# A change to a kernel

A Trainium2 kernel in raw Bass. Each change is traced through the code before it is run; then its result is given, and at the end why.

## The inputs

From the reference program:

~~~python
kernel_name = 'mk_seq_postln_d2_jaxref_r8_a54be9'
~~~

The reference program's inputs, by name, type and shape:

~~~text
L0_attn_x: float32 [2, 512, 512]
L0_attn_wq: float32 [512, 4096]
L0_attn_wk: float32 [512, 1024]
L0_attn_wv: float32 [512, 1024]
L0_attn_wo: float32 [4096, 512]
L0_ffn_W_gate: float32 [1376, 512]
L0_ffn_W_up: float32 [1376, 512]
L0_ffn_W_down: float32 [512, 1376]
L1_attn_Wq: float32 [512, 512]
L1_attn_Wk: float32 [512, 128]
L1_attn_Wv: float32 [512, 128]
L1_attn_Wo: float32 [512, 512]
L1_ffn_weight: float32 [512, 512]
L1_ffn_lora_A: float32 [8, 512, 16]
L1_ffn_lora_B: float32 [8, 16, 512]
L1_ffn_gw1: float32 [32, 512]
L1_ffn_gb1: float32 [32]
L1_ffn_ln_gamma: float32 [32]
L1_ffn_ln_beta: float32 [32]
L1_ffn_gw2: float32 [8, 32]
L1_ffn_gb2: float32 [8]
~~~

## The kernel

This version passes the check below. Parts that the changes do not touch are left out, as marked.

~~~python
from contextlib import ExitStack
import math
import numpy as np
import concourse.bass as bass
from concourse import mybir
from concourse.alu_op_type import AluOpType as ALU
F32 = mybir.dt.float32
F32R = mybir.dt.float32r
BF16 = mybir.dt.bfloat16
ACT = mybir.ActivationFunctionType
P = 128
BATCH, SEQ, D = 2, 512, 512
TOK = BATCH * SEQ
TILES = TOK // P
SEQ_TILES = SEQ // P
KC = D // P
# ... lines 17 to 34 left out
UNIT_PIECES = 5
# ... lines 36 to 51 left out
def aligned(at):
    return -(-at // 32) * 32
def weights_done(pair, kind, g, h=0):
# ... lines 55 to 65 left out
        mm = pe.matmul(out, a, b, start=(n == 0), stop=(n == len(steps) - 1))
# ... lines 67 to 76 left out
        self.xT_at = at
# ... lines 78 to 103 left out
def attention0(nc, t, x_T, weight_stream, x_rows, cos_T, sin_T, masks, ident_in, feed_weights, psum):
    ctx = ExitStack()
    with ctx:
        def sb(name, shape, dt=F32):
            return ctx.enter_context(nc.sbuf_tensor(name, shape, dt))
        sem = lambda name: ctx.enter_context(nc.semaphore(name))
# ... lines 110 to 112 left out
        wo_hi, wo_lo = (sb(f"wo_{n}", [P, 2, GROUP0, D], F32R) for n in ("hi", "lo"))
        first_out = nc.alloc_sbuf_tensor_at("first_out", [P, GROUP0, D], F32, offset=wo_at + 4 * GROUP0 * D)
        first_v = nc.alloc_sbuf_tensor_at("first_v", [P, 2, D], F32, offset=wo_at + 4 * 3 * GROUP0 * D)
        qT_hi, qT_lo = (sb(f"qT_{n}", [P, 2, GROUP0, SEQ], F32R) for n in ("hi", "lo"))
        kT_hi, kT_lo = (sb(f"kT_{n}", [P, 2, SEQ], F32R) for n in ("hi", "lo"))
        v_hi, v_lo = (sb(f"v_{n}", [P, TILES, 2 * P], F32R) for n in ("hi", "lo"))
# ... lines 119 to 121 left out
        wq_hi, wq_lo = (sb(f"wq_{n}", [P, GROUP0, KC, P], F32R) for n in ("hi", "lo"))
        assert aligned(nc.sbuf_base) >= feed.early_end
        wk_hi, wk_lo = (sb(f"wk_{n}", [P, KC, P], F32R) for n in ("hi", "lo"))
        wv_hi, wv_lo = (sb(f"wv_{n}", [P, KC, 2, P], F32R) for n in ("hi", "lo"))
# ... lines 126 to 128 left out
        pT_hi, pT_lo = (sb(f"pT_{n}", [P, 2, GROUP0 * P], F32R) for n in ("hi", "lo"))
        oT_at = aligned(nc.sbuf_base)
        oT_hi, oT_lo = (sb(f"oT_{n}", [P, 2, GROUP0 * P], F32R) for n in ("hi", "lo"))
# ... lines 132 to 134 left out
        turned = sb("turned", [P, 2, SEQ])
# ... lines 136 to 141 left out
        inv_sum = sb("inv_sum", [P, 2, GROUP0])
        gate = sb("gate", [P, 2])
        rows, ident = t["rows"], t["ident"]
        ps_s, ps_a, ps_t = psum[0:2], psum[2:4], psum[4:6]
        ps_o, ps_y = psum[6], psum[7]
# ... lines 147 to 155 left out
        turned_done, sin_done, cos_done = sem("turned_done"), sem("sin_done"), sem("cos_done")
        roped, rope_hi, rope_lo = sem("roped"), sem("rope_hi"), sem("rope_lo")
        v_ready, v_hi_done, v_lo_done = sem("v_ready"), sem("v_hi_done"), sem("v_lo_done")
        scored, masked, max_done = sem("scored"), sem("masked"), sem("max_done")
        exp_done, inv_done, probs_done = sem("exp_done"), sem("inv_done"), sem("probs_done")
        pT_ready, pT_hi_done, pT_lo_done = sem("pT_ready"), sem("pT_hi_done"), sem("pT_lo_done")
# ... lines 162 to 241 left out
        def _(act):
# ... lines 243 to 268 left out
            def rope_high(i, a, first=False):
                u, piece = divmod(a, UNIT_PIECES)
# ... lines 271 to 273 left out
            def high_values(i, tile):
                act.wait_ge(v_ready, TILES * i + tile + 1)
                act.activation(v_hi[:, tile % TILES, :], ps_t[1][:, 0:2 * P], ACT.Copy).then_inc(v_hi_done, 1)
            def exps(i, s):
                act.wait_ge(max_done, SLOTS * i + s + 1)
                width = key_tiles(s % 4)[1] * P
# ... lines 280 to 389 left out
        def _(pool):
# ... lines 391 to 417 left out
            def normalise(i, s):
                width = key_tiles(s % 4)[1] * P
# ... lines 420 to 431 left out
        def _(dve):
# ... lines 433 to 452 left out
            def rope_low(i, a, first=False):
                u, piece = divmod(a, UNIT_PIECES)
                hi = kT_hi[:, u % 2, :] if piece == 0 else qT_hi[:, u % 2, piece - 1, :]
                lo = kT_lo[:, u % 2, :] if piece == 0 else qT_lo[:, u % 2, piece - 1, :]
                dve.wait_ge(rope_hi, PAIR_PIECES * i + a + 1)
                dve.tensor_tensor(lo, turned_at(a, first), hi.bitcast(F32), ALU.subtract).then_inc(rope_lo, 1)
            def low_values(i, tile):
                dve.wait_ge(v_hi_done, TILES * i + tile + 1)
                dve.tensor_tensor(v_lo[:, tile % TILES, :], ps_t[1][:, 0:2 * P],
                                  v_hi[:, tile % TILES, :].bitcast(F32), ALU.subtract).then_inc(v_lo_done, 1)
            def mask_rows(i, s):
                width = key_tiles(s % 4)[1] * P
# ... lines 465 to 478 left out
            def normalise(i, s):
                invert(i, s)
                dve.wait_ge(inv_done, SLOTS * i + s + 1)
                width = key_tiles(s % 4)[1] * P
# ... lines 483 to 600 left out
        def _(pe):
            def project(i, a, steps=(0, 3 * KC), arriving=False):
                u, piece = divmod(a, UNIT_PIECES)
# ... lines 604 to 611 left out
                for n in range(*steps):
# ... lines 613 to 615 left out
                    mm = pe.matmul(ps_a[a % 2][:, :], w[hi][:, k, :], part[:, k, cols], start=(n == 0),
# ... lines 617 to 628 left out
            def scores(i, s):
# ... lines 630 to 633 left out
                for pair in range(2):
                    if s >= 1:
                        pe.wait_ge(masked, GROUP0 * (SLOTS * i + s - 1) + 2 * pair + 2)
                    for h in (2 * pair, 2 * pair + 1):
# ... lines 638 to 640 left out
                        for n, (q, k) in enumerate(steps):
                            mm = pe.matmul(ps_s[pair][:, (h % 2) * 2 * P:((h % 2) * 2 + count) * P], q[:, u % 2, h, at],
                                           k[:, u % 2, keys], start=(n == 0), stop=(n == 2))
                    mm.then_inc(scored, 1)
            def turn_probs(i, s, last):
                pe.wait_ge(probs_done, GROUP0 * (SLOTS * i + s + 1))
                for kb in range(key_tiles(s % 4)[1]):
# ... lines 648 to 650 left out
                    for h in range(GROUP0):
                        mm = pe.transpose(ps_t[kb][:, h * P:(h + 1) * P], probs[:, s % 2, h, kb * P:(kb + 1) * P],
# ... lines 653 to 674 left out
            def turn_x(n):
                for k in range(KC):
                    mm = pe.transpose(psum[4 + n][:, k * P:(k + 1) * P], rows[:, SEQ_TILES + n, k * P:(k + 1) * P], ident[:, :])
# ... lines 678 to 743 left out
def layout0(inputs):
# ... lines 745 to 750 left out
    def add(pair, n):
# ... lines 752 to 760 left out
    for pair in range(PAIRS):
# ... lines 762 to 775 left out
class Norm:
    def __init__(self, ctx, nc, name, rows, ident, eps, eps_set, transposed=True):
        sb = lambda n, shape: ctx.enter_context(nc.sbuf_tensor(f"{name}_{n}", shape, F32))
        sem = lambda n: ctx.enter_context(nc.semaphore(f"{name}_{n}"))
        self.rows, self.ident = rows, ident
# ... lines 781 to 786 left out
        self.sqrt_done, self.inv_done, self.normed = sem("sqrt_done"), sem("inv_done"), sem("normed")
        if transposed:
            self.turned, self.hi_done, self.lo_done = sem("turned"), sem("hi_done"), sem("lo_done")
# ... lines 790 to 807 left out
    def turn(self, pe, t):
# ... lines 809 to 811 left out
        for k in range(KC):
            mm = pe.transpose(self.banks[t % 2][:, k * P:(k + 1) * P], self.rows[:, t, k * P:(k + 1) * P], self.ident[:, :])
# ... lines 814 to 818 left out
        at = slice(t * P, (t + 1) * P)
# ... lines 820 to 824 left out
class Ahead:
    def __init__(self, nc, at, weights_at, banks, sems):
        def put(name, shape, at, dt=F32):
            return nc.alloc_sbuf_tensor_at("a1_" + name, shape, dt, offset=at)
        self.at, self.weights_at, self.banks = at, weights_at, banks
        self.xT = put("xT", [P, KC, 2, TOK], at, F32R)
        self.xT_hi, self.xT_lo = self.xT[:, :, 0, :], self.xT[:, :, 1, :]
        width = D + 2 * D // 4
        self.w_hi = put("w_hi", [P, KC, width], weights_at, F32R)
        self.w_lo = put("w_lo", [P, KC, width], weights_at + 4 * KC * width, F32R)
        self.raw_at = weights_at + 8 * KC * width
# ... lines 836 to 848 left out
def feed_forward0(nc, t, weight_stream, w_qkv, cos_in, sin_in, mask_in, psum):
    ctx = ExitStack()
    with ctx:
        sem = lambda name: ctx.enter_context(nc.semaphore(name))
# ... lines 853 to 949 left out
        def _(pe):
# ... lines 951 to 972 left out
            def down(tile, some, done=None):
                at = slice(tile * P, (tile + 1) * P)
                for f in some:
                    for h, w in ((hT_hi, wd_hi), (hT_hi, wd_lo), (hT_lo, wd_hi)):
                        mm = pe.matmul(ps_y[tile % 2][:, :], h[:, f, at], w[:, f, :], start=(f == 0 and h is hT_hi and w is wd_hi),
# ... lines 978 to 1000 left out
HEADS1, KV1 = 32, 8
HD1 = D // HEADS1
GROUP1 = HEADS1 // KV1
SCALE1 = HD1 ** -0.5
PARTS = 3
PAIR_ROWS = 2 * HD1
STACK = PARTS * PAIR_ROWS
UNITS1 = KV1 * BATCH
SLOTS1 = UNITS1 * GROUP1
KVW = 2 * KV1 * HD1
GROUP_COLS = GROUP1 * HD1
# ... lines 1012 to 1015 left out
PIECES = 3
TURNED_AT = {0: (0, 0), 1: (1, 0), 3: (1, 3 * P), 2: (2, 0)}
TURNED_WIDTH = (SEQ, SEQ, 2 * P)
# ... lines 1019 to 1029 stand in the diff
PARTS_AFTER = {0: [], 1: [0], 2: [1], 3: [2], 4: [3, 4], 5: [5], 6: [6]}
PART_BANKS = (4, 5, 4, 5, 4, 5, 4, 7, 7, 7)
# ... lines 1032 to 1041 left out
AHEAD = 6
def attention1(nc, t, w_o, w_f1, lora_b_in, small_in, result, psum):
    ctx = ExitStack()
    with ctx:
        def sb(name, shape, dt=F32):
            return ctx.enter_context(nc.sbuf_tensor("a1_" + name, shape, dt))
        sem = lambda name: ctx.enter_context(nc.semaphore("a1_" + name))
        rows, ident = t["rows"], t["ident"]
        def over(name, shape, at, dt=F32):
            return nc.alloc_sbuf_tensor_at("f1_" + name, shape, dt, offset=at)
        ahead = t["next"]
        xT_at = ahead.at
        xT, xT_hi, xT_lo, w_hi, w_lo = ahead.xT, ahead.xT_hi, ahead.xT_lo, ahead.w_hi, ahead.w_lo
        assert aligned(nc.sbuf_base) == xT_at
        sb("xT_place", [P, KC, 2, TOK])
        qT_hi, qT_lo = (sb(f"qT_{n}", [P, KC, TOK], F32R) for n in ("hi", "lo"))
        kT_at = aligned(nc.sbuf_base)
        kT_hi, kT_lo = (sb(f"kT_{n}", [P, TOK], F32R) for n in ("hi", "lo"))
        stack_at = aligned(nc.sbuf_base)
        q_stack = sb("q_stack", [P, 2, 2, SEQ], F32R)
        k_stack = sb("k_stack", [P, 2, 2, SEQ], F32R)
        assert aligned(nc.sbuf_base) == ahead.weights_at
        sb("w_place", [P, 2, KC, D + KVW])
        wo_hi, wo_lo = w_hi[:, :, 0:D], w_lo[:, :, 0:D]
# ... lines 1066 to 1098 stand in the diff
        h = sb("h", [P, TILES, GATE_H])
        hT = sb("hT", [P, 2, P])
        taken = [by_at]
        def over_by(name, shape, dt=F32):
            at = taken[0]
            taken[0] = aligned(at + 4 * math.prod(shape[1:]))
            return over(name, shape, at, dt)
# ... lines 1106 to 1119 left out
        names, at = {}, 0
        for name, width in SMALL.items():
            names[name] = small[:, at:at + width]
            at += width
        norm = t["norms"][1]
# ... lines 1125 to 1131 stand in the diff
        ps_gates = [psum[1][:, P:P + 4 * EXPERTS], psum[6][:, P:P + 4 * EXPERTS]]
        ps_count = psum[6][:, 2 * P:2 * P + 2 * EXPERTS]
        constants_in, weight_in, w_hi_done, w_lo_done = ahead.constants_in, ahead.weight_in, ahead.w_hi_done, ahead.w_lo_done
        pads_set = sem("pads_set")
# ... lines 1136 to 1150 stand in the diff
        side_hi_done, side_lo_done = sem("side_hi_done"), sem("side_lo_done")
        main_hi_done, main_lo_done = sem("main_hi_done"), sem("main_lo_done")
# ... lines 1153 to 1156 left out
        low_turned_done, low_hi_done, low_lo_done = sem("low_turned"), sem("low_hi_done"), sem("low_lo_done")
# ... lines 1158 to 1160 left out
        half = HD1 // 2
# ... lines 1162 to 1180 left out
        def _(sp):
# ... lines 1182 to 1184 left out
            def load_keys(u, version, arrived):
                b, g = divmod(u, KV1)
                for part, source in enumerate((kT_hi, kT_lo, kT_hi)):
                    to = part * PAIR_ROWS + version * HD1
                    sp.dma_start(k_stack[to:to + HD1, u % 2, version, :].bitcast(F32),
                                 source[g * HD1:(g + 1) * HD1, b * SEQ:(b + 1) * SEQ].bitcast(F32)).then_inc(arrived, 16)
            def load_queries(u, pair, arrived):
                b, g = divmod(u, KV1)
                first = (g % 2) * GROUP_COLS + pair * PAIR_ROWS
                for part, source in enumerate((qT_hi, qT_hi, qT_lo)):
                    sp.dma_start(q_stack[part * PAIR_ROWS:(part + 1) * PAIR_ROWS, u % 2, pair, :].bitcast(F32),
                                 source[first:first + PAIR_ROWS, g // 2, b * SEQ:(b + 1) * SEQ].bitcast(F32)).then_inc(arrived, 16)
# ... lines 1197 to 1203 left out
            sp.wait_ge(pads_set, 1)
            sp.wait_ge(part_lo, TURNS_OF[0])
            load_stacks(0)
            load_stacks(1)
            for u in range(2, UNITS1):
                if u == KV1:
                    sp.wait_ge(part_lo, TURNS_OF[1])
                sp.wait_ge(scored, PIECES * GROUP1 * (u - 1))
# ... lines 1212 to 1215 left out
                if u == KV1:
                    sp.wait_ge(w_lo_done, 3 * KC)
                    sp.dma_start(side_raw[:, :, :], w_f1.rearrange("k p c -> p k c")[:, :, D:]).then_inc(side_in, 16)
# ... lines 1219 to 1226 stand in the diff
            sp.wait_ge(stored, 16 * TILES)
        @block.scalar
        def _(act):
            norm.root(act, TILES - 1)
# ... lines 1231 to 1274 stand in the diff
                u, h = divmod(s, GROUP1)
# ... lines 1276 to 1289 stand in the diff
            def low_rows(tile):
                act.wait_ge(h_copied, tile + 1)
                act.activation(low[:, tile, :], ps_side[tile % 2][:, GATE_H:GATE_H + LORA], ACT.Copy).then_inc(low_copied, 1)
# ... lines 1293 to 1296 left out
            def turned_gates(part):
                act.wait_ge(gate_steps, 2 * part + 1)
                act.activation(hT[:, part, :], ps_hT[part], ACT.Relu).then_inc(hT_done, 1)
# ... lines 1300 to 1302 left out
                               scale=last.inv_deviation[:, tile:tile + 1]).then_inc(last.normed, 1)
            for tile in range(4):
# ... lines 1305 to 1313 stand in the diff
                    if tile == 2:
                        act.wait_ge(main_lo_done, KC)
# ... lines 1316 to 1335 left out
            for part in range(2):
                act.wait_ge(low_turned_done, part + 1)
                act.activation(low_T_hi[:, part * 512:(part + 1) * 512], ps_low[part][:, :], ACT.Copy).then_inc(low_hi_done, 1)
# ... lines 1339 to 1344 left out
        def _(pool):
            def out_weight(n):
                hi, lo, raw = out_half(n)
                pool.wait_ge(weight_in[n // 2], 32)
# ... lines 1349 to 1392 stand in the diff
                pool.tensor_copy(side_hi[:, k, :], side_raw[:, k, :]).then_inc(side_hi_done, 1)
# ... lines 1394 to 1411 stand in the diff
                    raise_diagonal(s - SIDE_SLOT - KC)
# ... lines 1413 to 1419 stand in the diff
        @block.vector
        def _(dve):
            ahead.add_row(dve, rows, norm, TILES - 1)
            norm.scale(dve, TILES - 1)
            dve.wait_ge(constants_in, 48)
            def rotate(tile):
                q_in = ps_q[tile][:, 0:D].rearrange("p (h d) -> p h d", d=HD1)
                k_in = ps_kv[tile][:, 0:KV1 * HD1].rearrange("p (h d) -> p h d", d=HD1)
                c, s_ = cos[:, tile % SEQ_TILES, :], sin[:, tile % SEQ_TILES, :]
# ... lines 1429 to 1431 left out
                for source, n, at in ((q_in, HEADS1, 0), (k_in, KV1, D)):
# ... lines 1433 to 1436 left out
                    for to, of in ((slice(0, half), slice(half, HD1)), (slice(half, HD1), slice(0, half))):
                        dve.tensor_tensor(out[:, :, to], source[:, :, of],
                                          s_[:, to].rearrange("p (a d) -> p a d", a=1).broadcast_to([P, n, half]),
                                          ALU.mult).then_inc(sin_done, 1)
            def low_part(j):
                dve.wait_ge(part_hi, j + 1)
                hi, lo, turned = part_tiles(j)
                dve.tensor_tensor(lo, turned, hi.bitcast(F32), ALU.subtract).then_inc(part_lo, 1)
            def maxima(s):
                if s >= GROUP1:
                    dve.wait_ge(pT_ready, PIECES * (s - GROUP1 + 1))
                for qt in ROW_TILES:
                    bank, at = SCORES_AT[qt]
                    seen = (qt + 1) * P
                    dve.wait_ge(scored, PIECES * s + bank + 1)
# ... lines 1452 to 1478 stand in the diff
                    norm.split_low(dve, TILES - 2 + tile)
                for j in PARTS_AFTER[tile]:
                    low_part(j)
# ... lines 1482 to 1498 stand in the diff
                instruction.then_inc(step_done, 1)
                dve.wait_ge(step_done, steps[0])
            def each_of(ap, n, width):
                return ap.rearrange("p (a c) -> p a c", a=1).broadcast_to([P, n, width])
            def each_column(ap, width, n):
                return ap.rearrange("p (t a) -> p t a", a=1).broadcast_to([P, n, width])
            def low_out(tile):
                at = slice(tile * P, (tile + 1) * P)
                dve.wait_ge(out_hi, tile + 1)
                dve.tensor_tensor(outT_lo[:, :, at], out_bank(tile), outT_hi[:, :, at].bitcast(F32),
                                  ALU.subtract).then_inc(out_lo, 1)
            def add_output(tile):
                dve.wait_ge(y_ready, tile + 1)
                dve.tensor_tensor(rows[:, tile, :], ps_y[tile % 2][:, :], rows[:, tile, :], ALU.add).then_inc(y_added, 1)
# ... lines 1513 to 1515 left out
            def shift_last(tile):
                one = slice(tile, tile + 1)
                dve.wait_ge(last.sqrt_done, tile + 1)
                dve.reciprocal(last.inv_deviation[:, one], last.deviation[:, one]).then_inc(last.inv_done, 1)
                dve.wait_ge(last.inv_done, tile + 1)
                dve.scalar_tensor_tensor(shift[:, one], last.mean_var[:, tile, 0:1], -1.0, last.inv_deviation[:, one],
                                         ALU.mult, ALU.mult).then_inc(shifted, 1)
            def gate_rows(tile):
                dve.wait_ge(side_ready, tile + 1)
                dve.tensor_tensor(h[:, tile, :], ps_side[tile % 2][:, 0:GATE_H], names["gb1"], ALU.add).then_inc(h_copied, 1)
# ... lines 1526 to 1528 left out
            def gate_scale(tile):
# ... lines 1530 to 1534 left out
                dve.tensor_tensor(h[:, tile, :], h[:, tile, :], names["beta"], ALU.add).then_inc(h_done, 1)
            def choose(part):
                tiles = range(4 * part, 4 * part + 4)
                some = slice(4 * part, 4 * part + 4)
                dve.wait_ge(gate_steps, 2 * part + 2)
# ... lines 1540 to 1547 left out
                step(dve.tensor_copy(top_at[:, some, :], top_index[:, some, :]))
                dve.tensor_tensor(gap[:, some], top[:, some, 1], top[:, some, 0], ALU.subtract).then_inc(choice_done, 1)
                for n in range(2):
                    found = dve.tensor_tensor(chosen[:, n, some, :], each_column(top_at[:, some, n], EXPERTS, 4),
                                              each_of(names["index"], 4, EXPERTS), ALU.is_equal)
                step(found)
                dve.tensor_reduce(count[:, part, :, :].rearrange("p n e -> p (n e)"),
# ... lines 1555 to 1561 stand in the diff
            for tile in range(TILES):
                add_output(tile)
# ... lines 1564 to 1599 left out
            for part in range(2):
                some = slice(4 * part, 4 * part + 4)
# ... lines 1602 to 1618 left out
        def _(pe):
            def turn_part(j):
# ... lines 1621 to 1627 left out
                if j == 7:
                    pe.wait_ge(sin_done, 4 * TILES)
                elif j >= 8:
                    pe.wait_ge(part_lo, j)
                elif j >= 2:
                    pe.wait_ge(part_lo, j - 1)
                for k, piece in enumerate(pieces):
                    mm = pe.transpose(ps_part[j][:, k * P:(k + 1) * P], piece, ident[:, :])
                mm.then_inc(part_ready, 1)
            def scores(s):
# ... lines 1638 to 1644 left out
                for piece, tiles in enumerate(((3,), (2, 0), (1,))):
                    if s >= 1:
                        pe.wait_ge(max_done, SEQ_TILES * (s - 1) + maxima_before(tiles[-1]))
                    for n, qt in enumerate(tiles):
                        at = SCORES_AT[qt][1]
                        mm = pe.matmul(ps_s[piece][:, at:at + (qt + 1) * P],
                                       q_stack[0:STACK, u % 2, h // 2, qt * P:(qt + 1) * P],
                                       k_stack[0:STACK, u % 2, h % 2, 0:(qt + 1) * P], start=True, stop=True,
                                       skip_group_check=True)
                    mm.then_inc(scored, 1)
            def turn(s):
                pe.wait_ge(exp_done, SEQ_TILES * (s + 1))
# ... lines 1657 to 1699 stand in the diff
                at = slice(tile * P, (tile + 1) * P)
                pe.wait_ge(norm.lo_done, tile + 1)
# ... lines 1702 to 1708 left out
                three(pe, ps_kv[tile][:, 0:KVW], [(xT_hi[:, k, at], xT_lo[:, k, at], w_hi[:, k, D:], w_lo[:, k, D:])
# ... lines 1710 to 1712 left out
                if tile == 2:
                    pe.wait_ge(ahead.y_added, TILES)
                for j in PARTS_AFTER.get(tile, []):
                    turn_part(j)
                if tile == TILES - 2:
                    pe.wait_ge(v_done, TILES - 2)
# ... lines 1719 to 1739 stand in the diff
                    mm = pe.transpose(ps_out[tile % 2][:, k * P:(k + 1) * P], o_tok[:, tile, k * P:(k + 1) * P],
                                      ident[:, :])
                mm.then_inc(out_turned, 1)
            def project_out(tile):
# ... lines 1744 to 1746 left out
                at = slice(tile * P, (tile + 1) * P)
# ... lines 1748 to 1756 left out
            def main(tile):
                at = slice(tile * P, (tile + 1) * P)
                for k in range(KC):
                    for a, b in ((xT_hi, main_hi), (xT_hi, main_lo), (xT_lo, main_hi)):
                        pe.matmul(ps_main[tile % AHEAD][:, :], a[:, k, at], b[:, k, :],
                                  start=(k == 0 and a is xT_hi and b is main_hi), stop=False)
            def turn_gates(part):
                pe.wait_ge(h_done, 4 * part + 4)
                pe.transpose(ps_hT[part], h[:, 4 * part:4 * part + 4, :].rearrange("p t c -> p (t c)"),
                             ident[:, :]).then_inc(gate_steps, 1)
            def gate(part):
                pe.wait_ge(hT_done, part + 1)
                pe.matmul(ps_gates[part], hT[:, part, :], names["gw2"], start=True, stop=True).then_inc(gate_steps, 1)
            def low_rank(tile):
                at = slice(tile * P, (tile + 1) * P)
                for a, b in ((low_T_hi, b_hi), (low_T_hi, b_lo), (low_T_lo, b_hi)):
                    mm = pe.matmul(ps_main[tile % AHEAD][:, :], a[:, at], b[:, :], start=False, stop=(a is low_T_lo))
                mm.then_inc(sum_ready, 1)
# ... lines 1775 to 1786 stand in the diff
                    norm2.turn(pe, tile - 2)
                if tile == 3:
# ... lines 1789 to 1805 left out
            main(4)
            pe.wait_ge(low_copied, TILES - 1)
# ... lines 1808 to 1814 stand in the diff
                               start=(part == 0), stop=(part == 1))
            mm.then_inc(counted, 1)
            main(1)
            pe.wait_ge(low_copied, TILES)
            for part in range(2):
                pe.wait_ge(weighted, part + 1)
                for j in range(4):
                    mm = pe.transpose(ps_low[part][:, j * P:(j + 1) * P], low[:, 4 * part + j, :], ident[:, :])
                mm.then_inc(low_turned_done, 1)
# ... lines 1824 to 1855 left out
def program(nc, a, out):
    with ExitStack() as ctx:
        rows = ctx.enter_context(nc.sbuf_tensor("rows", [P, TILES, D], F32))
        ident = ctx.enter_context(nc.sbuf_tensor("identity", [P, P], F32))
        psum = [ctx.enter_context(nc.psum_tensor(f"bank{n}", [P, 512], F32)) for n in range(8)]
# ... lines 1861 to 1865 left out
        sem = lambda name: ctx.enter_context(nc.semaphore(name))
# ... lines 1867 to 1886 left out
~~~

## The check

Each version is built for the chip and then run in the instruction-level simulator with its race detector on. The run must end, and the outputs must be finite and agree with the reference within bounds. A version can fail by a data race, a semaphore race, a deadlock, NaN or inf, wrong values, a read of memory that it has not written, or a refusal by the build. The simulator fills memory that was never written with NaN and refuses most reads of bytes that still belong to an earlier tile.

## Change 1, to the kernel above

~~~diff
--- before.py
+++ after.py
@@ -1019,11 +1019,12 @@
 KEY_TILES = (0, 1, 3, 2)
 HEAD_PROBS = 2 * SEQ + 2 * P
 STACK_DMAS = 16 * (2 * PARTS + 2 * PARTS)
-HALF = P // 2
-ONE_AT = 2 * HD1
-PAIRS1 = 2 * UNITS1
+RING = 6
+VALUE_COLS = HD1 + 2
+HEAD_ROWS = P // GROUP1
+APPLY_KEYS = ((0, 3), (1, 2))
 SIDE_SLOT = 44
-AHEAD_SCORES, AHEAD_MAXIMA, AHEAD_EXPS, BEHIND_APPLY = 3, 2, 1, 1
+AHEAD_SCORES, AHEAD_MAXIMA, AHEAD_EXPS = 3, 2, 1
 CONSTANTS = 3
 TURNS = [("q", 0), ("q", 1), ("q", 2), ("q", 3), ("k", 0), ("q", 4), ("q", 5), ("q", 6), ("q", 7), ("k", 1)]
 TURNS_OF = {0: 5, 1: 10}
@@ -1066,33 +1067,34 @@
         staged_at = aligned(nc.sbuf_base)
         assert staged_at == ahead.raw_at
         staged = sb("staged", [P, 2, D + KVW])
-        v_now = sb("v_now", [P, 2, SEQ_TILES, 3 * HALF], F32R)
+        free_at = aligned(nc.sbuf_base)
+        assert free_at + 4 * 3 * D <= ahead.raw_at + 4 * KC * (D + KVW)
         cos, sin, mask = ahead.cos, ahead.sin, ahead.mask
         sb("tables_place", [P, (ahead.end - aligned(nc.sbuf_base)) // 4])
         q_tok = sb("q_tok", [P, TILES, D])
         k_tok_at = aligned(nc.sbuf_base)
         k_tok = sb("k_tok", [P, TILES, KV1 * HD1])
-        v_tok = sb("v_tok", [P, UNITS1, SEQ_TILES, HD1])
+        v_flat = sb("v_tok", [P, UNITS1 * SEQ_TILES * VALUE_COLS + HEAD_ROWS])
+        v_tok = v_flat[:, 0:UNITS1 * SEQ_TILES * VALUE_COLS].rearrange("p (u t c) -> p u t c", u=UNITS1, t=SEQ_TILES)
         o_tok = q_tok
         probs = sb("probs", [P, GROUP1, HEAD_PROBS])
-        flat, pT_size = xT[:, :, :, :].rearrange("p k h c -> p (k h c)"), 2 * PIECES * SEQ
-        pT_hi, pT_lo = (flat[:, n * pT_size:(n + 1) * pT_size].rearrange("p (n a c) -> p n a c", n=2, a=PIECES)
-                        for n in range(2))
-        pT_raw_at = aligned(nc.sbuf_base)
-        pT_raw = sb("pT_raw", [P, 2, SEQ])
+        pT = over("pT", [P, RING, HEAD_PROBS], xT_at)
+        b_at = aligned(nc.sbuf_base)
+        sb("b_place", [P, 2, D])
         oT_now = sb("oT_now", [P, SEQ])
-        o_sum = sb("o_sum", [P, SEQ_TILES, 2, HD1])
         by_at = aligned(nc.sbuf_base)
         by_cos, by_sin = sb("by_cos", [P, D + KV1 * HD1]), sb("by_sin", [P, D + KV1 * HD1])
         neg_max = sb("neg_max", [P, GROUP1, SEQ_TILES])
-        inv_sum = sb("inv_sum", [P, SEQ_TILES, 2])
+        inv_sum = sb("inv_sum", [P, SEQ_TILES, GROUP1])
         outT_hi, outT_lo = qT_hi, qT_lo
         side_hi, side_lo = w_hi[:, :, D:], w_lo[:, :, D:]
         side_raw = over("side_raw", [P, KC, SIDE], staged_at)
         b_raw = over("b_raw", [P, D], staged_at + 4 * KC * SIDE)
-        main_raw = [over(f"main_raw{n}", [P, 2, D], xT_at + 4 * (2 * pT_size + n * 2 * D)) for n in range(2)]
+        main_first = over("main_first", [P, 1, D], xT_at + 4 * RING * HEAD_PROBS)
+        main_rest = over("main_rest", [P, KC - 1, D], free_at)
+        main_raw = [main_first[:, 0, :]] + [main_rest[:, k, :] for k in range(KC - 1)]
         main_hi, main_lo = (over(f"main_{n}", [P, KC, D], stack_at + 4 * KC * D * i, F32R) for i, n in enumerate(("hi", "lo")))
-        b_hi, b_lo = (over(f"b_{n}", [P, D], pT_raw_at + 4 * D * i, F32R) for i, n in enumerate(("hi", "lo")))
+        b_hi, b_lo = (over(f"b_{n}", [P, D], b_at + 4 * D * i, F32R) for i, n in enumerate(("hi", "lo")))
         low_T_hi, low_T_lo = (over(f"low_T_{n}", [P, TOK], k_tok_at + 4 * TOK * i, F32R) for i, n in enumerate(("hi", "lo")))
         small = sb("small", [P, sum(SMALL.values())])
         low = sb("low", [P, TILES, LORA])
@@ -1125,7 +1127,7 @@
         norm2 = t["norms"][2].attach(psum[4:6], xT_hi, xT_lo)
         last = t["norms"][3]
         ps_q, ps_kv, ps_part = [psum[n] for n in Q_BANKS], [psum[n] for n in KV_BANKS], [psum[n] for n in PART_BANKS]
-        ps_s, ps_t, ps_o, ps_turn = psum[0:3], psum[3:6], psum[6], psum[7]
+        ps_s, ps_t, ps_o = psum[0:3], psum[3:6], psum[6:8]
         ps_out, ps_y, ps_side = psum[0:2], psum[2:4], psum[6:8]
         ps_main, ps_low = psum[0:6], psum[6:8]
         ps_hT = [psum[1][:, 0:P], psum[6][:, 0:P]]
@@ -1136,15 +1138,12 @@
         qkv_ready, sin_done, v_done = sem("qkv_ready"), sem("sin_done"), sem("v_done")
         tok_done = sem("tok_done")
         part_ready, part_hi, part_lo = sem("part_ready"), sem("part_hi"), sem("part_lo")
-        v_hi_done, v_lo_done = sem("v_hi_done"), sem("v_lo_done")
         first_stack_in = sem("first_stack_in")
         stack_in = [sem(f"stack_in{n}") for n in range(2)]
         scored, max_done, exp_done = sem("scored"), sem("max_done"), sem("exp_done")
-        pT_ready, pT_copied = sem("pT_ready"), sem("pT_copied")
-        pT_hi_done, pT_hi_pool = sem("pT_hi_done"), sem("pT_hi_pool")
-        pT_lo_dve, pT_lo_pool = sem("pT_lo_dve"), sem("pT_lo_pool")
+        pT_ready, pT_dve, pT_act = sem("pT_ready"), sem("pT_dve"), sem("pT_act")
         applied, o_read, o_turned = sem("applied"), sem("o_read"), sem("o_turned")
-        inv_done, low_read, summed, finished = sem("inv_done"), sem("low_read"), sem("summed"), sem("finished")
+        inv_done, finished = sem("inv_done"), sem("finished")
         out_turned, out_hi, out_lo = sem("out_turned"), sem("out_hi"), sem("out_lo")
         y_ready, y_added = sem("y_ready"), sem("y_added")
         side_in, main_in = sem("side_in"), sem("main_in")
@@ -1219,8 +1218,8 @@
                     sp.dma_start(b_raw[:, :], lora_b_in).then_inc(side_in, 16)
                 if u == KV1 + 1:
                     sp.dma_start(small[:, :], small_in).then_inc(main_in, 16)
-                    for n in range(2):
-                        sp.dma_start(main_raw[n][:, :, :], w_f1[2 * n:2 * n + 2].rearrange("k p c -> p k c")[:, :, 0:D]).then_inc(main_in, 16)
+                    for place, some in ((main_first, slice(0, 1)), (main_rest, slice(1, KC))):
+                        sp.dma_start(place[:, :, :], w_f1[some].rearrange("k p c -> p k c")[:, :, 0:D]).then_inc(main_in, 16)
             for tile in range(TILES):
                 sp.wait_ge(last.normed, tile + 1)
                 sp.dma_start(result[tile * P:(tile + 1) * P, :], rows[:, tile, :]).then_inc(stored, 16)
@@ -1231,44 +1230,36 @@
             def copy_values(tile):
                 b, at = divmod(tile, SEQ_TILES)
                 act.wait_ge(sin_done, 4 * (tile + 1))
-                act.activation(v_tok[:, b * KV1:(b + 1) * KV1, at, :],
+                act.activation(v_tok[:, b * KV1:(b + 1) * KV1, at, 0:HD1],
                                ps_kv[tile][:, KV1 * HD1:KVW].rearrange("p (g d) -> p g d", d=HD1),
                                ACT.Copy).then_inc(v_done, 1)
             def high_part(j):
                 act.wait_ge(part_ready, j + 1)
                 hi, _, turned = part_tiles(j)
                 act.activation(hi, turned, ACT.Copy).then_inc(part_hi, 1)
-            def high_values(u):
-                if u >= 2:
-                    act.wait_ge(applied, GROUP1 * (u - 1))
-                act.activation(v_now[:, u % 2, :, HALF:HALF + HD1], v_tok[:, u, :, :],
-                               ACT.Copy).then_inc(v_hi_done, 1)
             def exps(s):
                 h = s % GROUP1
                 for qt in ROW_TILES:
                     act.wait_ge(max_done, SEQ_TILES * s + maxima_before(qt))
                     act.activation(row_probs(s, qt), row_probs(s, qt), ACT.Exp, bias=neg_max[:, h, qt:qt + 1],
                                    scale=-1.0).then_inc(exp_done, 1)
-            def high_turned(s):
-                if s >= 2:
-                    act.wait_ge(applied, s - 1)
-                act.wait_ge(pT_ready, PIECES * s + 1)
-                act.activation(pT_raw[:, s % 2, :], ps_t[0][:, :], ACT.Copy).then_inc(pT_copied, 1)
+            def copy_turned(s):
+                if s >= RING:
+                    act.wait_ge(applied, 2 * ((s - RING) // GROUP1 + 1))
                 for piece in (1, 2):
-                    width = TURNED_WIDTH[piece]
+                    width, at = TURNED_WIDTH[piece], piece * SEQ
                     act.wait_ge(pT_ready, PIECES * s + piece + 1)
-                    act.activation(pT_hi[:, s % 2, piece, 0:width], ps_t[piece][:, 0:width], ACT.Copy).then_inc(pT_hi_done, 1)
+                    act.activation(pT[:, s % RING, at:at + width], ps_t[piece][:, 0:width], ACT.Copy).then_inc(pT_act, 1)
             for tile in range(TILES - 1):
                 if tile < 2:
                     norm.high(act, TILES - 2 + tile)
+                if tile == 0:
+                    act.wait_ge(pads_set, 2)
                 copy_values(tile)
                 for j in PARTS_AFTER[tile]:
                     high_part(j)
                 if tile == SEQ_TILES + 1:
                     act.wait_ge(v_done, SEQ_TILES)
-                    act.wait_ge(pads_set, 3)
-                    high_values(0)
-                    high_values(1)
                 if tile == TILES - 2:
                     exps(0)
             for s in range(SLOTS1 + 2):
@@ -1276,14 +1267,12 @@
                 if s + AHEAD_EXPS < SLOTS1:
                     exps(s + AHEAD_EXPS)
                 if s < SLOTS1:
-                    high_turned(s)
+                    copy_turned(s)
                 if s == 0:
                     copy_values(TILES - 1)
                     act.wait_ge(v_done, TILES)
                 if s in PARTS_IN_LOOP:
                     high_part(PARTS_IN_LOOP[s])
-                if h == 2 and 2 <= u + 1 < UNITS1:
-                    high_values(u + 1)
             def high_out(tile):
                 act.wait_ge(out_turned, tile + 1)
                 act.activation(outT_hi[:, :, tile * P:(tile + 1) * P], out_bank(tile), ACT.Copy).then_inc(out_hi, 1)
@@ -1305,9 +1294,8 @@
                 high_out(tile)
             act.wait_ge(main_raised, KC)
             for k in range(KC):
-                act.activation(main_hi[:, k, :], main_raw[k // 2][:, k % 2, :], ACT.Copy).then_inc(main_hi_done, 1)
+                act.activation(main_hi[:, k, :], main_raw[k], ACT.Copy).then_inc(main_hi_done, 1)
             act.wait_ge(side_in, 32)
-            act.wait_ge(pT_lo_pool, SLOTS1)
             act.activation(b_hi[:, :], b_raw[:, :], ACT.Copy).then_inc(main_hi_done, 1)
             for tile in range(TILES):
                 if tile >= 2:
@@ -1349,44 +1337,17 @@
                 pool.tensor_copy(hi, raw).then_inc(w_hi_done, 1)
                 pool.wait_ge(w_hi_done, KC + n + 1)
                 pool.tensor_tensor(lo, raw, hi.bitcast(F32), ALU.subtract).then_inc(w_lo_done, 1)
-            def low_values(u):
-                pool.wait_ge(v_hi_done, u + 1)
-                at = v_now[:, u % 2, :, HALF:HALF + 2 * HD1]
-                pool.tensor_tensor(at[:, :, HD1:2 * HD1], v_tok[:, u, :, :], at[:, :, 0:HD1].bitcast(F32),
-                                   ALU.subtract).then_inc(v_lo_done, 1)
             pool.memset(k_stack[:, :, :, :].bitcast(F32), 0.0).then_inc(pads_set, 1)
-            pool.memset(v_now[:, :, :, :].bitcast(F32), 0.0).then_inc(pads_set, 1)
-            pool.wait_ge(pads_set, 2)
-            pool.memset(v_now[:, :, :, HALF + ONE_AT:HALF + ONE_AT + 1].bitcast(F32), 1.0).then_inc(pads_set, 1)
+            pool.memset(v_flat[:, :], 1.0).then_inc(pads_set, 1)
             def turn_rows(tile):
                 pool.wait_ge(sin_done, 4 * (tile + 1))
                 pool.tensor_tensor(q_tok[:, tile, :], by_cos[:, 0:D], by_sin[:, 0:D], ALU.add).then_inc(tok_done, 1)
                 pool.tensor_tensor(k_tok[:, tile, :], by_cos[:, D:], by_sin[:, D:], ALU.add).then_inc(tok_done, 1)
             for tile in range(TILES - 1):
                 turn_rows(tile)
-                if tile == SEQ_TILES + 1:
-                    low_values(0)
-                    low_values(1)
-            def low_turned(s):
-                if s >= 2:
-                    pool.wait_ge(applied, s - 1)
-                pool.wait_ge(pT_copied, s + 1)
-                pool.tensor_copy(pT_hi[:, s % 2, 0, :], pT_raw[:, s % 2, :]).then_inc(pT_hi_pool, 1)
-                pool.wait_ge(pT_hi_pool, s + 1)
-                pool.tensor_tensor(pT_lo[:, s % 2, 0, :], pT_raw[:, s % 2, :], pT_hi[:, s % 2, 0, :].bitcast(F32),
-                                   ALU.subtract).then_inc(pT_lo_pool, 1)
-            def finish(n):
-                u, pair = divmod(n, 2)
-                b, g = divmod(u, KV1)
-                at = g * GROUP_COLS + pair * PAIR_ROWS
-                pool.wait_ge(summed, n + 1)
-                pool.tensor_tensor(o_tok[:, b * SEQ_TILES:(b + 1) * SEQ_TILES, at:at + PAIR_ROWS].rearrange(
-                    "p t (h d) -> p t h d", d=HD1), o_sum[:, :, :, :],
-                                   inv_sum[:, :, :].rearrange("p t (h a) -> p t h a", a=1).broadcast_to(
-                                       [P, SEQ_TILES, 2, HD1]), ALU.mult).then_inc(finished, 1)
             def raise_diagonal(k):
                 pool.wait_ge(main_in, 48)
-                diagonal = main_raw[k // 2][:, k % 2, k * P:(k + 1) * P]
+                diagonal = main_raw[k][:, k * P:(k + 1) * P]
                 pool.tensor_tensor(diagonal, diagonal, ident[:, :], ALU.add).then_inc(main_raised, 1)
             def side_weight(k):
                 pool.wait_ge(side_in, 32)
@@ -1394,18 +1355,11 @@
                 pool.wait_ge(side_hi_done, k + 1)
                 pool.tensor_tensor(side_lo[:, k, :], side_raw[:, k, :], side_hi[:, k, :].bitcast(F32),
                                    ALU.subtract).then_inc(side_lo_done, 1)
-            for s in range(SLOTS1 + 2):
-                u, h = divmod(s, GROUP1)
-                if s < SLOTS1:
-                    low_turned(s)
-                if s == 0:
-                    turn_rows(TILES - 1)
+            turn_rows(TILES - 1)
+            for s in range(2, SLOTS1):
+                pool.wait_ge(pT_dve, s)
                 if s in OUT_SLOTS:
                     out_weight(OUT_SLOTS.index(s))
-                if s % 2 == 1 and s >= 3:
-                    finish((s - 3) // 2)
-                if h == 2 and 2 <= u + 1 < UNITS1:
-                    low_values(u + 1)
                 if SIDE_SLOT <= s < SIDE_SLOT + KC:
                     side_weight(s - SIDE_SLOT)
                 if SIDE_SLOT + KC <= s < SIDE_SLOT + 2 * KC:
@@ -1413,7 +1367,7 @@
             pool.memset(ones[:, :], 1.0).then_inc(pads_set, 1)
             for k in range(KC):
                 pool.wait_ge(main_hi_done, k + 1)
-                pool.tensor_tensor(main_lo[:, k, :], main_raw[k // 2][:, k % 2, :], main_hi[:, k, :].bitcast(F32),
+                pool.tensor_tensor(main_lo[:, k, :], main_raw[k], main_hi[:, k, :].bitcast(F32),
                                    ALU.subtract).then_inc(main_lo_done, 1)
             pool.wait_ge(main_hi_done, KC + 1)
             pool.tensor_tensor(b_lo[:, :], b_raw[:, :], b_hi[:, :].bitcast(F32), ALU.subtract).then_inc(main_lo_done, 1)
@@ -1452,27 +1406,28 @@
                     dve.tensor_tensor_reduce(row_probs(s, qt), ps_s[bank][:, at:at + seen], mask[:, SEQ - seen:SEQ],
                                              -SCALE1, HIGHEST, ALU.add, ALU.min,
                                              neg_max[:, s % GROUP1, qt:qt + 1]).then_inc(max_done, 1)
-            def low_turned(s):
-                for piece in (1, 2):
-                    width = TURNED_WIDTH[piece]
-                    dve.wait_ge(pT_hi_done, 2 * s + piece)
-                    dve.tensor_tensor(pT_lo[:, s % 2, piece, 0:width], ps_t[piece][:, 0:width],
-                                      pT_hi[:, s % 2, piece, 0:width].bitcast(F32), ALU.subtract).then_inc(pT_lo_dve, 1)
+            def copy_turned(s):
+                if s >= RING:
+                    dve.wait_ge(applied, 2 * ((s - RING) // GROUP1 + 1))
+                dve.wait_ge(pT_ready, PIECES * s + 1)
+                dve.tensor_copy(pT[:, s % RING, 0:SEQ], ps_t[0][:, :]).then_inc(pT_dve, 1)
             def evacuate(n):
                 dve.wait_ge(applied, 2 * (n + 1))
                 if n >= 1:
                     dve.wait_ge(o_turned, n)
-                dve.tensor_copy(oT_now[:, :], ps_o[:, :]).then_inc(o_read, 1)
+                dve.tensor_copy(oT_now[:, :], ps_o[n % 2][:, :]).then_inc(o_read, 1)
             def join(n):
-                turned = ps_turn[:, :].rearrange("p (t h d) -> p t h d", t=SEQ_TILES, h=2)
+                b, g = divmod(n, KV1)
+                turned = ps_o[n % 2][:, :].rearrange("p (t h d) -> p t h d", t=SEQ_TILES, h=GROUP1)
                 dve.wait_ge(o_turned, n + 1)
                 if n >= 1:
                     dve.wait_ge(finished, n)
-                dve.reciprocal(inv_sum[:, :, :], turned[:, :, :, ONE_AT]).then_inc(inv_done, 1)
-                dve.tensor_copy(o_sum[:, :, :, :], turned[:, :, :, HD1:2 * HD1]).then_inc(low_read, 1)
-                dve.wait_ge(low_read, n + 1)
+                dve.reciprocal(inv_sum[:, :, :], turned[:, :, :, HD1]).then_inc(inv_done, 1)
                 dve.wait_ge(inv_done, n + 1)
-                dve.tensor_tensor(o_sum[:, :, :, :], turned[:, :, :, 0:HD1], o_sum[:, :, :, :], ALU.add).then_inc(summed, 1)
+                dve.tensor_tensor(o_tok[:, b * SEQ_TILES:(b + 1) * SEQ_TILES, g * GROUP_COLS:(g + 1) * GROUP_COLS].rearrange(
+                    "p t (h d) -> p t h d", d=HD1), turned[:, :, :, 0:HD1],
+                                  inv_sum[:, :, :].rearrange("p t (h a) -> p t h a", a=1).broadcast_to(
+                                      [P, SEQ_TILES, GROUP1, HD1]), ALU.mult).then_inc(finished, 1)
             for tile in range(TILES - 1):
                 rotate(tile)
                 if tile < 2:
@@ -1482,17 +1437,17 @@
             maxima(0)
             maxima(1)
             rotate(TILES - 1)
-            for s in range(SLOTS1 + 2):
-                if s % 2 == 1 and s >= 3:
-                    evacuate((s - 3) // 2)
+            for s in range(SLOTS1 + 3):
+                if s % GROUP1 == 2 and s >= GROUP1:
+                    evacuate(s // GROUP1 - 1)
                 if s + AHEAD_MAXIMA < SLOTS1:
                     maxima(s + AHEAD_MAXIMA)
                 if s < SLOTS1:
-                    low_turned(s)
+                    copy_turned(s)
                 if s in PARTS_IN_LOOP:
                     low_part(PARTS_IN_LOOP[s])
-                if s % 2 == 1 and 3 <= s < SLOTS1 + 1:
-                    join((s - 3) // 2)
+                if s % GROUP1 == 3 and GROUP1 <= s < SLOTS1:
+                    join(s // GROUP1 - 1)
             steps = [0]
             def step(instruction):
                 steps[0] += 1
@@ -1555,7 +1510,7 @@
                                   chosen[:, :, some, :].rearrange("p n t e -> p n e t"), mybir.AxisListType.X,
                                   ALU.add).then_inc(choice_done, 1)
             low_out(0)
-            join(PAIRS1 - 1)
+            join(UNITS1 - 1)
             for tile in range(1, 4):
                 low_out(tile)
             dve.wait_ge(main_in, 48)
@@ -1657,43 +1612,43 @@
                 for piece, tiles in enumerate(((0,), (1, 3), (2,))):
                     if s >= 1:
                         if piece == 0:
-                            pe.wait_ge(pT_copied, s)
+                            pe.wait_ge(pT_dve, s)
                         else:
-                            pe.wait_ge(pT_lo_dve, 2 * (s - 1) + piece)
+                            pe.wait_ge(pT_act, 2 * (s - 1) + piece)
                     for kb in tiles:
                         for qt in range(kb, SEQ_TILES):
                             at = TURNED_AT[kb][1] + (qt - kb) * P
                             mm = pe.transpose(ps_t[piece][:, at:at + P], row_probs(s, qt)[:, kb * P:(kb + 1) * P], ident[:, :])
                     mm.then_inc(pT_ready, 1)
-            def apply(s):
-                u, h = divmod(s, GROUP1)
-                if s == 0:
+            def apply(u, part):
+                if u == 0 and part == 0:
                     pe.wait_ge(v_done, TILES)
-                if h == 0:
-                    pe.wait_ge(v_lo_done, u + 1)
-                if h % 2 == 0 and s >= 2:
-                    pe.wait_ge(o_read, s // 2)
-                pe.wait_ge(pT_lo_pool, s + 1)
-                pe.wait_ge(pT_lo_dve, 2 * (s + 1))
-                window = HALF - (h % 2) * HALF
-                for kb in KEY_TILES:
+                    pe.wait_ge(pads_set, 2)
+                    pe.wait_ge(sin_done, 4 * TILES)
+                if u == 1 and part == 0:
+                    pe.wait_ge(part_lo, len(TURNS))
+                if u >= 2 and part == 0:
+                    pe.wait_ge(finished, u - 1)
+                if part == 0:
+                    pe.wait_ge(pT_dve, GROUP1 * (u + 1))
+                    pe.wait_ge(pT_act, 2 * GROUP1 * (u + 1))
+                for kb in APPLY_KEYS[part]:
                     piece, at = TURNED_AT[kb]
-                    width = SEQ - kb * P
-                    for part in (pT_hi, pT_lo):
-                        mm = pe.matmul(ps_o[:, kb * P:SEQ], v_now[:, u % 2, kb, window:window + P],
-                                       part[:, s % 2, piece, at:at + width],
-                                       start=(h % 2 == 0 and kb == 0 and part is pT_hi),
-                                       stop=(h % 2 == 1 and kb == KEY_TILES[-1] and part is pT_lo),
-                                       skip_group_check=True)
+                    at += piece * SEQ
+                    value = (u * SEQ_TILES + kb) * VALUE_COLS
+                    for h in range(GROUP1):
+                        mm = pe.matmul(ps_o[u % 2][h * HEAD_ROWS:(h + 1) * HEAD_ROWS, kb * P:SEQ],
+                                       v_flat[:, value:value + HEAD_ROWS],
+                                       pT[:, (GROUP1 * u + h) % RING, at:at + SEQ - kb * P],
+                                       start=(kb == APPLY_KEYS[0][0]), stop=(kb == APPLY_KEYS[-1][-1]),
+                                       skip_group_check=True, tile_position=(0, h * HEAD_ROWS))
                 mm.then_inc(applied, 1)
             def turn_output(n):
                 pe.wait_ge(o_read, n + 1)
-                if n >= 1:
-                    pe.wait_ge(summed, n)
-                else:
+                if n == 0:
                     pe.wait_ge(part_lo, len(TURNS))
                 for j in range(SEQ_TILES):
-                    mm = pe.transpose(ps_turn[:, j * P:(j + 1) * P], oT_now[:, j * P:(j + 1) * P], ident[:, :])
+                    mm = pe.transpose(ps_o[n % 2][:, j * P:(j + 1) * P], oT_now[:, j * P:(j + 1) * P], ident[:, :])
                 mm.then_inc(o_turned, 1)
             pe.wait_ge(w_lo_done, KC)
             for tile in range(TILES):
@@ -1719,21 +1674,21 @@
                     pe.wait_ge(norm.lo_done, TILES)
                     scores(0)
             pe.wait_ge(part_lo, PARTS_AFTER[TILES - 2][0] + 1)
-            for s in range(SLOTS1 + 1):
+            for s in range(SLOTS1 + 2):
                 if s < SLOTS1:
                     turn(s)
-                if BEHIND_APPLY <= s < SLOTS1 + BEHIND_APPLY:
-                    apply(s - BEHIND_APPLY)
+                if s >= GROUP1 and s % GROUP1 < 2:
+                    apply(s // GROUP1 - 1, s % GROUP1)
                 if s == 0:
                     scores(2)
-                if s % 2 == 1 and s >= 3:
-                    turn_output((s - 3) // 2)
+                if s % GROUP1 == 3 and s >= GROUP1:
+                    turn_output(s // GROUP1 - 1)
                 if s + AHEAD_SCORES < SLOTS1:
                     scores(s + AHEAD_SCORES)
                 if s in PARTS_IN_LOOP:
                     turn_part(PARTS_IN_LOOP[s])
             def turn_out(tile):
-                pe.wait_ge(finished, PAIRS1 * (tile // SEQ_TILES + 1) // BATCH)
+                pe.wait_ge(finished, UNITS1 * (tile // SEQ_TILES + 1) // BATCH)
                 if tile >= 2:
                     pe.wait_ge(out_lo, tile - 1)
                 for k in range(KC):
@@ -1775,12 +1730,12 @@
             pe.wait_ge(max_done, SEQ_TILES * SLOTS1)
             turn_out(0)
             turn_out(1)
-            turn_output(PAIRS1 - 1)
+            turn_output(UNITS1 - 1)
             turn_out(2)
             turn_out(3)
             pe.wait_ge(w_lo_done, 3 * KC)
-            pe.wait_ge(pT_copied, SLOTS1)
-            pe.wait_ge(pT_lo_dve, 2 * SLOTS1)
+            pe.wait_ge(pT_dve, SLOTS1)
+            pe.wait_ge(pT_act, 2 * SLOTS1)
             for tile in range(TILES):
                 project_out(tile)
                 if tile >= 2:
@@ -1808,7 +1763,7 @@
             turn_gates(1)
             gate(1)
             main(5)
-            pe.wait_ge(pads_set, 4)
+            pe.wait_ge(pads_set, 3)
             pe.wait_ge(choice_done, 4)
             for part in range(2):
                 mm = pe.matmul(ps_count, ones[:, :], count[:, part, :, :].rearrange("p n e -> p (n e)"),
~~~

### Trace

1. The hunks in order.
 - Constants: RING=6, VALUE_COLS=HD1+2=18, HEAD_ROWS=32, APPLY_KEYS=((0,3),(1,2)). HALF, ONE_AT, PAIRS1 and BEHIND_APPLY go.
 - SBUF: `v_now`, `pT_hi/lo`, `pT_raw` and `o_sum` go. `v_flat`, `pT` at xT_at, `b_place`, a wider `inv_sum`, `main_first` and `main_rest` come.
 - PSUM: `ps_o` becomes banks 6 and 7; `ps_turn` goes.
 - Semaphores: pT_dve and pT_act replace the copy set; v_hi_done, v_lo_done, summed and low_read go.
 - SP: the main weight arrives as 1+3 chunks.
 - ACT: `copy_values` into columns 0:HD1, `copy_turned` for pieces 1 and 2, no `high_values`.
 - Pool: memset of `v_flat`, lighter loop.
 - DVE: `copy_turned` for piece 0, `evacuate` and `join` per unit.
 - PE: `apply(u, part)` with column tiles, `turn_output` into ps_o, new counts.

2. Space and overlays. `pT` holds 6*1280=7680 elements at xT_at. xT holds 4*2*1024=8192, and `main_first` takes the last 512, an exact fit. `free_at` is raw_at+6144 bytes; `main_rest` is 3*512*4=6144, ending at raw_at+12288. The assert's right side is 4*4*768=12288, so it holds. `tables_place` now starts at free_at and still ends at ahead.end, reserving the old v_now bytes. `v_flat` is 1184 elements, +640 bytes; o_sum leaves −512, inv_sum +32. Net growth is 160 bytes; the total cannot be formed.

3. Does `pT` overwrite xT while projections still read it? The first writes wait `pT_ready`, raised by transposes that PE issues after all projection tiles. The Trainium skill's TensorE page says matmuls start and complete in program order, so xT is finished. `main_first` loads at u=9 behind a wait on `scored` of 12*8=96, also after the projections. At the other end it overlaps xT_lo of k=3, columns 512 on, a smaller clash with norm2 than the old main_raw. ACT's `main_lo_done, KC` wait stands at tile 2 of that loop.

4. Are the 32-column windows written? `pool.memset(v_flat[:, :], 1.0)` covers all 1184 columns. ACT waits `pads_set, 2` before `copy_values(0)`, which writes columns 0:16 of each block of 18; columns 16 and 17 stay 1. The last window starts at 63*18=1134 and ends at 1166. The 14 foreign columns are finite values. Apply(0,0) waits v_done 8, covering every block. Pool's counts are k_stack 1, v_flat 2, ones 3, and PE's late wait became 3. The memset is a much earlier write to these bytes than before. Whether the previous block still reads them is not printed; k_stack's memset stands at the same point.

5. Accumulation. Head h writes partitions 32h to 32h+31, quadrant h, at tile_position (0,32h), with K=128 and M=32. `start=(kb == 0)` writes all 512 columns, then kb=3 adds to 384:512, kb=1 to 128:512 and kb=2 to 256:512, where stop is set. Do four starts in one bank clear one another? The Trainium skill's PSUM page gives the cleared region as the bank times the quadrants written, so quadrants are independent. All matmuls share row tile 0, so the row-tile collision does not arise. Operands are both F32, in SBUF. Piece offsets: kb 0 at 0, kb 1 at 512, kb 3 at 512+384, kb 2 at 1024, matching the copied widths 512, 512, 256.

6. Ring. At s=6, both copies wait applied ≥ 2*((0)//4+1)=2; slot 0 belongs to unit 0. At s=9 it is still 2 (slot 3). At s=10 it is 4, since slot 4 is unit 1. PE runs apply(0) at s=4,5, needing pT_dve 4 and pT_act 8 from slots 0-3. Apply(1) runs at s=8,9, needing 8 and 16; slot 8's transposes precede it and, of the copies, need only slot 7's. No cycle: copy of slot 10 waits on apply(1,1), which needs slots up to 7 plus turn(9), and turn(9) needs copies of 8 (applied 2). Last: slot 63 waits 2*(57//4+1)=30, apply(14) at s=60,61.

7. Output chain. DVE s=6 evacuates unit 0 (applied 2), PE s=7 turns it after o_read 1, DVE s=7 joins after o_turned 1. DVE at s=7 first does maxima(9), needing scores(9) from PE s=6, and copy_turned(7), needing turn(7), which PE issues before turn_output. PE's turn(7) needs copies of slot 6, done by DVE and ACT at s=6. No cycle. Middle: apply(2) at s=12 writes bank 6 after finished 1; join(0) was the last reader. The transposes of unit n use its own bank, after o_read. oT_now is rewritten only after o_turned n.

8. Ends. Apply(15) runs at s=64,65; PE's range is 66. DVE's s=66 evacuates 15; joins in the loop reach 14 at s=63. PE does turn_out(0), turn_out(1), needing finished 8, then turn_output(15). DVE does low_out(0), join(15), which needs o_turned 16. Turn_out(2) needs out_lo 1 from low_out(0). Later tiles need 16. Closed.

9. Bank 7 handover. Parts 7-9 use bank 7. Apply(1,0) waits part_lo 10. PARTS_IN_LOOP is left out; the old turn_output(0) at s=3 waited for the same count, so those parts must come in slots below 3. Bank 6: apply(0,0) waits v_done 8 and sin_done 32, closing on both readers of tile 7.

10. `join` view: block t, head h, 32 wide; index 16 is the row sum. Reciprocal reads PSUM and writes [P,4,4]. The multiply has one PSUM input, with the scale broadcast from SBUF behind `inv_done`. Columns g*64+h*16 match the old layout. o_tok aliases q_tok, last read by turn_part; turn_output(0) waits part_lo 10 first.

11. Pool. The loop begins at s=2, so an OUT_SLOTS entry of 0 or 1 would be skipped; that line is left out. Slots 44-51 keep the side weights and diagonals. main_in totals 16+32=48, as waited. The removed `pT_lo_pool` wait guarded pT_raw under b_hi; `b_place` has no other user.

12. Weighing: no fault was found on printed lines. The riskiest new access is the rewrite of a `pT` ring slot that apply still reads; `wait_ge(applied, 2 * ((s - RING) // GROUP1 + 1))` closes it. What remains open is the early `v_flat` memset, OUT_SLOTS and the builder's view of fp32 with tile_position. The forecast is a pass.

Verdict before the run: it passes the check (chance of passing: 77 in 100).

### Result

The version passed the check. It also gave the right result on a Trainium2 chip.

## Why change 1 passed

A near version failed with a data race:

~~~text
RaceCondition: Single-core race (core 0)
WRITE(a1_v_tok) without proper synchronization with prior op WRITE(a1_v_tok) which is Pool instruction #294, but this WRITE is only synchronized with Pool instructions through #292.
Prior Instruction I-7610 :  PL Memset out=[dt.float32@a1_v_tok_set:[[1184, 128], [1, 1184]]] mode=Const constant=1065353216  update:S[a1_pads_set]++1
Current Instruction I-6612 : ACT Activation wait:S[a1_sin_done]>=4 out=[dt.float32@a1_v_tok_set:[[1184, 128], [72, 8], [1, 16]]] in=[dt.float32@bank6_set+128:[[512, 128], [1, 128]], 0, 1, 0] func=ActivationFunctionType.Copy  update:S[a1_v_done]++1
~~~

From that version to this one:

~~~diff
--- before.py
+++ after.py
@@ -1254,4 +1254,6 @@
                 if tile < 2:
                     norm.high(act, TILES - 2 + tile)
+                if tile == 0:
+                    act.wait_ge(pads_set, 2)
                 copy_values(tile)
                 for j in PARTS_AFTER[tile]:
~~~

The easiest place to break is the new initialisation of `v_flat`. Pool runs `pool.memset(v_flat[:, :], 1.0)` over all 1184 columns, and ACT's `copy_values` then writes columns 0:16 of each 18-column block of the same bytes. The ones must land first, or they overwrite values.

Nothing else orders the two. `copy_values(0)` waits `sin_done`, which DVE's `rotate` raises without waiting for this memset. The new `act.wait_ge(pads_set, 2)` at tile 0 closes it: of the three Pool memsets that raise `pads_set`, the k_stack one gives 1 and the `v_flat` one gives 2, so 2 means the `v_flat` memset completed. Later tiles follow on ACT's queue.

The near version differs from this one only by lacking those two lines. Its message names the pair: ACT's write I-6612, which waits only `S[a1_sin_done]>=4`, against Pool's memset I-7610, Pool instruction #294, with ordering known only through #292.

The rule, that engines are ordered only through semaphores, comes from the Trainium skill's architecture page; the message applies it. In the earlier kernel `v_tok` had no memset, so its copies needed no such wait. What the near version does on the chip is not run.

The trace in hindsight. The deciding step is 4, which quotes `pads_set, 2` before `copy_values(0)` with the right counts (k_stack 1, v_flat 2). It does not say that `sin_done` alone leaves the two writes unordered, and step 12 names the `pT` ring as riskiest instead.



Steps 4, 9 and 11 leaned on left-out lines: the previous block's last reads, PARTS_IN_LOOP and OUT_SLOTS. The passing run shows none of these breaks the check, and that the builder accepts the fp32 column tiles.

Not examined: `main_rest` lies over the raw weight staging. SP's `w_lo_done, 3 * KC` wait at u == KV1, ahead of the load at KV1 + 1, covers the out-weight halves, but those lie in `staged`, which ends at `free_at`, where `main_rest` starts; whether `side_raw` and `b_raw` reach `main_rest` depends on SIDE, not printed.

To carry over. When a change fills a whole buffer on one engine and another engine then writes parts of it, find the wait in the second engine's own stream that counts that fill; a wait on a third engine's semaphore does not cover it unless that engine waited for the fill.
